# A change to a kernel

A Trainium2 kernel in raw Bass. Each change is traced through the code before it is run; then its result is given, and at the end why.

## The inputs

The reference program's inputs, by name, type and shape:

~~~text
L0_attn_x_bld: float32 [8, 512, 256]
L0_attn_Wq: float32 [256, 16, 64]
L0_attn_Wkv_down: float32 [256, 64]
L0_attn_Wk_up: float32 [64, 16, 64]
L0_attn_Wv_up: float32 [64, 16, 64]
L0_attn_Wout: float32 [16, 64, 256]
L0_ffn_gate_w: float32 [256, 16]
L0_ffn_gate_b: float32 [16]
L0_ffn_shared_wg: float32 [256, 128]
L0_ffn_shared_wu: float32 [256, 128]
L0_ffn_shared_wd: float32 [128, 256]
L0_ffn_experts_wg: float32 [16, 256, 128]
L0_ffn_experts_wu: float32 [16, 256, 128]
L0_ffn_experts_wd: float32 [16, 128, 256]
L1_attn_W_DQ: float32 [128, 16]
L1_attn_W_UQ: float32 [16, 128]
L1_attn_W_DKV: float32 [256, 16]
L1_attn_W_UKV: float32 [32, 256]
L1_attn_W_QR: float32 [64, 16]
L1_attn_W_KR: float32 [64, 16]
L1_attn_W_O: float32 [16, 16]
L1_attn_q_norm_w: float32 [16]
L1_attn_k_norm_w: float32 [16]
L1_ffn_W_fc: float32 [1024, 256]
L1_ffn_W_proj: float32 [256, 1024]
~~~

## The kernel

This version passes the check below. Parts that the changes do not touch are left out, as marked.

~~~python
from contextlib import ExitStack
import numpy as np
import concourse.bass as bass
from concourse import mybir
from concourse.alu_op_type import AluOpType as ALU
F32 = mybir.dt.float32
R32 = mybir.dt.float32r
U32 = mybir.dt.uint32
I32 = mybir.dt.int32
ACT = mybir.ActivationFunctionType
AX = mybir.AxisListType
P = 128
B, L, D = 8, 512, 256
KT = D // P
TT = L // P
NT = B * TT
H = 16
LD = 64
NPAIR = H // 2
E, I = 16, 128
NW = E + 1
HD = D // H
FF = 1024
NF = FF // P
# ... lines 25 to 42 left out
    def sb(self, name, shape, dt=F32):
        return self.ctx.enter_context(self.nc.sbuf_tensor(f"{self.stage}_{name}", shape, dt))
    def ps(self, name):
        return self.ctx.enter_context(self.nc.psum_tensor(f"{self.stage}_{name}", [P, 512], F32))
    def sem(self, name, from1=False):
        self.sems.append(self.nc.alloc_semaphore(f"{self.stage}_{name}" + ("_from1" if from1 else "")))
        return self.sems[-1]
# ... lines 50 to 52 left out
def due(value):
    return not isinstance(value, int) or value > 0
class Softmax:
    def __init__(self, S, C, ring, normed):
        self.C, self.ring, self.normed = C, ring, normed
# ... lines 58 to 119 left out
    def copy_group(self, eng, n, h, g):
# ... lines 121 to 123 left out
        if g == 1:
            eng.tensor_copy(out, src).then_inc(self.s_pt_dve, 1)
        else:
            eng.activation(out, src, ACT.Copy).then_inc(self.s_pt_act, 1)
# ... lines 128 to 154 left out
def over_batches(slot, eng, lag, ahead=1):
# ... lines 156 to 172 left out
def layer0_attention(nc, X, folded, C, A, s_const, meanwhile):
    with ExitStack() as ctx:
        S = Held(nc, ctx, "a0")
# ... lines 176 to 181 left out
        with ExitStack() as pctx:
# ... lines 183 to 197 left out
            with nc.Block() as blk:
                @blk.sync
                def _(sp):
                    sp.dma_start(wqT[:], A["wqT"]).then_inc(s_wqk, 16)
                    sp.dma_start(wkT[:], A["wkT"]).then_inc(s_wqk, 16)
                    sp.dma_start(wvT[:], A["wvT"]).then_inc(s_wvo, 16)
                    sp.dma_start(wo[:], A["wo"]).then_inc(s_wvo, 16)
                    for c in range(2):
                        sp.dma_start(wdn2[:, :, c, :], A["wdn"].rearrange("(k p) c -> p k c", p=P)
                                     ).then_inc(s_wdn, 16)
                    sp.dma_start(xT[:], A["xT"][0:1, :, :].rearrange("o (k p) t -> p (o k) t", p=P)
                                 ).then_inc(s_xT, 16)
                    sp.dma_start(C.ident[:], A["ident"]).then_inc(s_const, 16)
                    sp.dma_start(C.mask[:], A["mask"]).then_inc(s_const, 16)
                    sp.wait_ge(s_const, 32)
                    sp.wait_ge(s_wdn, 32)
                @blk.tensor
                def _(pe):
# ... lines 216 to 247 left out
                def _(act):
                    loads = [(wdq[:], A["wdq"]), (wuqT[:], A["wuqT"]),
                             (wdkv[:], A["wdkv"].rearrange("(c p) d -> p c d", p=P)),
                             (wukT[:], A["wukT"].rearrange("(c p) d -> p c d", p=P)),
                             (wuvT[:], A["wuvT"].rearrange("(c p) d -> p c d", p=P)),
                             (wkr[:], A["wkr"]), (wqr[:], A["wqr"]), (woT[:], A["woT"]),
                             (block[:], A["block"]), (qk_norm[:], A["qk_norm"]), (mean8[:], A["mean8"])]
                    for dst, src in loads:
                        act.dma_start(dst, src).then_inc(s_w1, 16)
                    for n in range(4):
                        act.wait_ge(s_qk, n + 1)
                        act.activation(wqk[:, n // 2, 512 * (n % 2):512 * (n % 2 + 1)], pqk[n % 2][:],
                                       ACT.Copy, scale=LD ** -0.5).then_inc(s_cp, 1)
                @blk.vector
                def _(dve):
                    dve.wait_ge(s_w1, 16 * 11)
                    dve.tensor_scalar(qk_norm[:, 0:1], qk_norm[:, 0:1], HD ** -0.5, None, ALU.mult
                                      ).then_inc(s_c, 1)
                    for n, to in enumerate((SQ, SK, SG)):
                        dve.wait_ge(s_p, n + 1)
                        dve.tensor_tensor(w[:, to, :], ps[n][:, 0:P], block[:], ALU.mult).then_inc(s_c, 1)
                    dve.wait_ge(s_p, 4)
                    dve.tensor_copy(vc[:], ps[3][0:HD, 0:P]).then_inc(s_vc, 1)
                    for p in range(NPAIR):
                        dve.wait_ge(s_vo, p + 1)
                        dve.tensor_copy(wvo[:, p, :], pvo[p % 2][:, 0:D]).then_inc(s_cv, 1)
                    dve.wait_ge(s_p, 5)
                    dve.tensor_tensor(w[:, SV, :], ps[0][:, 0:P], block[:], ALU.mult).then_inc(s_c, 1)
                @blk.gpsimd
                def _(pool):
                    pool.memset(C.minus_half[:], -0.5)
# ... lines 279 to 296 left out
        with nc.Block() as blk:
            @blk.sync
            def _(sp):
                def load_x(b):
                    sp.wait_ge(s_q, b * NPAIR)
                    sp.sem_inc(s_pass_sp, 1)
                    sp.wait_ge(s_v, b)
                    sp.sem_inc(s_pass_sp, 1)
                    sp.dma_start(xT[:], A["xT"][bass.ds(b, 1), :, :].rearrange(
                        "o (k p) t -> p (o k) t", p=P)).then_inc(s_xT, 16)
                def load_tokens(b):
                    sp.wait_ge(ln.s_sum, b * TT + 1)
                    sp.sem_inc(s_pass_sp, 1)
                    sp.dma_start(xtok[:], A["x"][bass.ds(b, 1), :, :].rearrange(
                        "o (t p) d -> p (o t) d", p=P)).then_inc(s_xtok, 16)
                def low_words(b, p):
                    for c in range(2):
                        sp.wait_ge(s_qlo, b * (2 * NPAIR) + 2 * p + c + 1)
                        sp.sem_inc(s_pass_sp, 1)
                        rows, to = slice(LD * c, LD * (c + 1)), slice(LD * (1 - c), LD * (2 - c))
                        sp.dma_start(qs[to, p % 2, c, :].bitcast(F32),
                                     qlow[rows, p % 2, :].bitcast(F32)).then_inc(s_qdma[p % 2][c], 16)
                def low_words_and_tokens(b):
                    for p in range(1, NPAIR):
                        low_words(b, p)
                        if p == 4:
                            load_tokens(b)
                low_words(0, 0)
                with sp.Fori(0, B - 1) as b:
                    low_words_and_tokens(b)
                    load_x(b + 1)
                    low_words(b + 1, 0)
                low_words_and_tokens(B - 1)
            @blk.tensor
            def _(pe):
# ... lines 332 to 388 left out
                def slot(b, h):
# ... lines 390 to 405 left out
            def _(act):
# ... lines 407 to 419 left out
                def slot(b, h):
# ... lines 421 to 442 left out
            def _(dve):
                def q_low(b, p):
                    for c in range(2):
                        rows = slice(LD * c, LD * (c + 1))
                        dve.wait_ge(s_qhi, b * (2 * NPAIR) + 2 * p + c + 1)
                        dve.tensor_tensor(qlow[rows, p % 2, :], ps_q[rows, :],
                                          qs[rows, p % 2, c, :].bitcast(F32),
                                          ALU.subtract).then_inc(s_qlo, 1)
                def keys(b):
                    dve.wait_ge(s_kh, b + 1)
                    dve.tensor_tensor(kl[:], ps_kv[:], kh[:].bitcast(F32), ALU.subtract
                                      ).then_inc(s_kl, 1)
                def slot(b, h):
                    more = not (isinstance(b, int) and b == B - 1)
                    sm.vector_slot(dve, b, h)
                    if h % 2 == 0 and h + 2 < H:
                        q_low(b, h // 2 + 1)
                    if h == NEXT and more:
                        q_low(b + 1, 0)
                    if h == H - 1 and more:
                        keys(b + 1)
                    for t in OUT.get(h, ()):
                        if t == 0:
                            dve.wait_ge(s_xtok, b * 16 + 16)
                        dve.wait_ge(s_out, b * TT + t + 1 + 1)
                        ln.add(dve, b, t, ps_kv[:, 0:D], xtok[:, t, :])
                    if h == H + 6:
                        ln.write(dve, b)
                keys(0)
                q_low(0, 0)
                start_at_one(dve, ln.s_sum, ln.s_x, sm.s_pt_dve)
                over_batches(slot, dve, LAG)
            @blk.gpsimd
            def _(pool):
                for b in range(B):
                    meanwhile(pool, b)
                    ln.root(pool, b)
class LayerNorm:
    def __init__(self, S, C, X, n):
        self.C, self.X, self.n = C, X, n
# ... lines 483 to 488 left out
    def add(self, dve, b, t, u, v):
        if t == 0:
            dve.wait_ge(self.s_x, b * self.n + 1)
        dve.tensor_tensor(self.res[:, t, :], u, v, ALU.add).then_inc(self.s_sum, 1)
        dve.wait_ge(self.s_sum, b * self.n + t + 1 + 1)
        self.statistics(dve, b, t)
    def statistics(self, dve, b, t):
        dve.bn_stats(self.stats[:, t, :], self.res[:, t, :]).then_inc(self.s_stat, 1)
        dve.wait_ge(self.s_stat, b * self.n + t + 1)
        dve.sem_inc(self.passed, 1)
        dve.bn_aggr(self.mv[:, t, :], self.stats[:, t, :]).then_inc(self.s_mv, 1)
    def root(self, pool, b, at=0, n=None):
        n = n or self.n
        pool.wait_ge(self.s_mv, b * n + n)
        pool.sem_inc(self.passed_pool, 1)
        rstd = self.rstd[:, at:at + n]
        pool.tensor_scalar(rstd, self.mv[:, at:at + n, 1], LN_EPS, None, ALU.add).then_inc(self.s_var, 1)
        pool.wait_ge(self.s_var, b + 1)
        pool.sem_inc(self.passed_pool, 1)
        pool.tensor_tensor(rstd, rstd, self.C.minus_half[:, 0:n], ALU.pow).then_inc(self.s_rstd, 1)
    def write(self, dve, b):
        dve.wait_ge(self.s_rstd, b + 1)
        for t in range(self.n):
            dve.tensor_scalar(self.X[:, bass.ds(b * self.n + t, 1), :].rearrange("p o d -> p (o d)"),
                              self.res[:, t, :], self.mv[:, t, 0:1], self.rstd[:, t:t + 1],
                              ALU.subtract, ALU.mult).then_inc(self.s_x, 1)
NS = 80
SLOTS = NS * P
# ... lines 517 to 523 stand in the diff
        self.tok = [S.sb(f"tok{j}", [P, GT, D]) for j in range(2)]
        self.xs = [S.sb(f"xs{j}", [P, KT, GL]) for j in range(2)]
        self.ps = [S.ps(f"ps_turn{k}") for k in range(KT)]
        self.s_tok, self.s_turn, self.s_xs = S.sem("tok"), S.sem("turn"), S.sem("xs")
        self.passed = S.sem("tok_pass")
    def fetch(self, pool, g, j):
        if not isinstance(g, int) or g >= 2:
            if due(g * KT - KT):
                pool.wait_ge(self.s_turn, g * KT - KT)
            pool.sem_inc(self.passed, 1)
        pool.tensor_copy(self.tok[j][:], self.X[:, bass.ds(g * GT, GT), :]).then_inc(self.s_tok, 1)
# ... lines 535 to 553 left out
class ExpertStore:
    def __init__(self, nc, ctx):
        S = Held(nc, ctx, "es")
        self.wgu = S.sb("wgu", [P, E, KT * 2 * I])
        self.wd = S.sb("wd", [I, E, D])
        self.shared_gu, self.shared_d = S.sb("shared_gu", [P, KT, 2, I]), S.sb("shared_d", [I, D])
        self.gate, self.bias = S.sb("gate", [P, KT, E]), S.sb("bias", [P, E])
        self.iota, self.tiota = S.sb("iota", [P, E]), S.sb("tiota", [P, NS])
# ... lines 562 to 599 stand in the diff
            ES.bias, ES.iota, ES.tiota, ES.before, ES.thr, ES.lower)
        wgu, wd = ES.shared_gu, ES.shared_d
        ones = S.sb("ones", [P, P])
        xs = S.sb("xs", [P, KT, NT * P])
        sig = S.sb("sig", [P, NT, E])
        top = S.sb("top", [P, NT, 8])
        tidx = S.sb("tidx", [P, NT, 8], U32)
        idx = S.sb("idx", [P, NT, 2])
        total = S.sb("total", [P, NT])
        hot = [S.sb(f"hot{c}", [P, NT, E]) for c in range(2)]
        count = S.sb("count", [P, NT, E])
        scan = [S.sb("scan0", [P, NT, E]), S.sb("scan1", [P, NT, E])]
        pos = S.sb("pos", [P, NT, E])
        big = S.sb("big", [P, E, 32])
        prod = S.sb("prod", [P, E, E])
        tiles, first, after = S.sb("tiles", [P, E]), S.sb("first", [P, E]), S.sb("after", [P, E])
# ... lines 616 to 621 stand in the diff
        ps_turn = [S.ps(f"ps_turn{k}") for k in range(KT)]
        ps_g = [S.ps("ps_g0"), S.ps("ps_g1")]
        ps_u = [S.ps("ps_u0"), S.ps("ps_u1")]
# ... lines 625 to 635 stand in the diff
            else:
                eng.wait_ge(s_hid_late, g - HALF + 1)
        def product(eng, g):
            eng.wait_ge(s_silu, g + 1)
            eng.wait_ge(s_lin, g + 1)
            if g >= 2:
# ... lines 642 to 660 stand in the diff
                def turn(g):
                    for k in range(KT):
                        if g >= 1:
                            pe.wait_ge(s_xs, KT * (g - 1) + k + 1)
                        for t in range(GT):
                            last = pe.transpose(ps_turn[k][:, P * t:P * (t + 1)],
                                                X[:, g * GT + t, P * k:P * (k + 1)], C.ident[:])
                        last.then_inc(s_turn, 1)
# ... lines 669 to 678 left out
                def up(g):
                    j = g % 2
                    if g >= 2:
                        pe.wait_ge(s_silu, g - 1)
                        pe.wait_ge(s_lin, g - 1)
                    else:
                        pe.wait_ge(s_biased, NG - 1 + g)
                    for c, ps in enumerate((ps_g[j], ps_u[j])):
# ... lines 687 to 689 left out
                        last.then_inc(s_gu, 1)
                def down(g):
                    need_hid(pe, g)
                    for c in range(2):
                        if g >= 1:
                            pe.wait_ge(s_kept, 2 * (g - 1) + c + 1)
                        for t in range(2):
                            last = pe.matmul(ps_d[c][:, D * t:D * (t + 1)],
                                             hid[g % 2][:, P * (2 * c + t):P * (2 * c + t + 1)], wd[:],
                                             start=True, stop=True)
                        last.then_inc(s_down, 1)
                def ranks():
                    pe.wait_ge(s_ones, 1)
                    pe.wait_ge(s_count, NG)
# ... lines 704 to 709 stand in the diff
                        turn(g + 1)
                    gate(g)
# ... lines 712 to 721 stand in the diff
                    for k in range(KT):
                        act.wait_ge(s_turn, KT * g + k + 1)
                        act.activation(xs[:, k, g * GL:(g + 1) * GL], ps_turn[k][:], ACT.Copy).then_inc(s_xs, 1)
                def squash(g):
                    act.wait_ge(s_biased, g + 1)
                    act.activation(sig[:, tiles_of(g), :], sig[:, tiles_of(g), :], ACT.Sigmoid).then_inc(s_sig, 1)
                def parts(g):
                    j = g % 2
                    if g >= 2:
                        need_hid(act, g - 2)
                    act.wait_ge(s_gu, 2 * g + 1)
                    act.activation(gact[j][:], ps_g[j][:], ACT.Silu).then_inc(s_silu, 1)
                    act.wait_ge(s_gu, 2 * g + 2)
                    act.activation(lin[j][:], ps_u[j][:], ACT.Copy).then_inc(s_lin, 1)
                def results(g):
                    for c in range(2):
                        act.wait_ge(s_down, 2 * g + c + 1)
                        act.activation(base[:, g * GT + 2 * c:g * GT + 2 * c + 2, :],
                                       ps_d[c][:].rearrange("p (t d) -> p t d", d=D), ACT.Copy).then_inc(s_kept, 1)
                for g in range(NG):
                    keep(g)
                    if g >= 1:
                        squash(g - 1)
# ... lines 745 to 753 stand in the diff
                done = [0]
                def do(ins):
                    done[0] += 1
                    ins.then_inc(s_v, 1)
                    dve.wait_ge(s_v, done[0])
                def biased(g):
                    dve.wait_ge(s_gate, g + 1)
                    dve.tensor_tensor(sig[:, tiles_of(g), :],
                                      ps_g[g % 2][:, 0:GT * E].rearrange("p (t e) -> p t e", e=E),
                                      bias[:].unsqueeze(1).to_broadcast([P, GT, E]), ALU.add).then_inc(s_biased, 1)
                def choose(g):
# ... lines 765 to 775 left out
                    for c in range(2):
                        dve.tensor_tensor(hot[c][:, at, :], iota[:].unsqueeze(1).to_broadcast([P, GT, E]),
                                          idx[:, at, c].unsqueeze(2).to_broadcast([P, GT, E]),
                                          ALU.is_equal).then_inc(s_v, 1)
# ... lines 780 to 783 left out
                dve.wait_ge(ES.s_small, ES.small)
# ... lines 785 to 804 left out
                do(dve.tensor_tensor(prod[:], tiles[:].unsqueeze(1).to_broadcast([P, E, E]), lower[:],
                                     ALU.mult))
                do(dve.tensor_reduce(first[:], prod[:], AX.X, ALU.add))
                do(dve.tensor_tensor(after[:], first[:], tiles[:], ALU.add))
                do(dve.tensor_scalar(first[:], first[:], float(P), None, ALU.mult))
                do(dve.tensor_tensor(pos[:], run[:], tot, ALU.subtract))
                do(dve.tensor_tensor(pos[:], pos[:], rank, ALU.add))
                do(dve.tensor_tensor(pos[:], pos[:], first[:].unsqueeze(1).to_broadcast([P, NT, E]), ALU.add))
# ... lines 813 to 832 stand in the diff
        z = [S.sb(f"z{r}", [P, D]) for r in range(R)]
        y = [S.sb(f"y{r}", [P, D]) for r in range(R)]
        zT = [S.sb(f"zT{r}", [P, KT, P]) for r in range(2)]
        gact = [S.sb(f"gact{r}", [P, I]) for r in range(2)]
        hid = [S.sb(f"hid{r}", [P, I]) for r in range(2)]
        hidT = [S.sb(f"hidT{r}", [I, P]) for r in range(2)]
        ps_zT, ps_gu, ps_hT, ps_y = ([S.ps(f"{n}{r}") for r in range(2)]
                                     for n in ("ps_zT", "ps_gu", "ps_hT", "ps_y"))
        s_z, s_out = [S.sem(f"z{r}") for r in range(R)], [S.sem(f"out{r}") for r in range(R)]
        s_zT, s_zTc, s_gu, s_silu, s_hid, s_hT, s_hTc, s_y, s_yc, s_pass = (
            S.sem(n) for n in ("zT", "zTc", "gu", "silu", "hid", "hT", "hTc", "y", "yc", "pass"))
        def walk(eng, slot, first=0, last=NS + 3):
            for n in range(first, R):
                slot(n, n // R, n % R)
            with eng.Fori(1, NS // R - 1) as q:
                for r in range(R):
                    slot(q * R + r, q, r)
            for n in range(NS - R, last):
                slot(n, n // R, n % R)
        def within(n, back=0):
            return not isinstance(n, int) or back <= n < NS + back
# ... lines 854 to 879 stand in the diff
                    return pe.value_load(tile_expert[0:1, bass.ds(m, 1)], min_val=0, max_val=E - 1)
                def slot(n, q, r):
                    e_down = None
                    if within(n, 3):
                        e_down = kept[r - 2] if r >= 2 else expert_of(n - 3)
                    e_up = kept[r] = expert_of(n - 1) if within(n, 1) else None
                    if within(n):
                        j = r % 2
                        pe.wait_ge(s_z[r], q * 16 + 16)
# ... lines 889 to 893 left out
                        last.then_inc(s_zT, 1)
                    if within(n, 1):
                        m, j = n - 1, (r - 1) % 2
                        pe.wait_ge(s_zTc, m + 1)
                        if due(m - 1):
                            pe.wait_ge(s_hid, m - 1)
# ... lines 900 to 903 left out
                        last.then_inc(s_gu, 1)
                    if within(n, 2):
                        m, j = n - 2, r % 2
                        pe.wait_ge(s_hid, m + 1)
                        if due(m - 1):
                            pe.wait_ge(s_hTc, m - 1)
                        pe.transpose(ps_hT[j][:, 0:P], hid[j][:], C.ident[:]).then_inc(s_hT, 1)
# ... lines 911 to 917 left out
                kept = {}
# ... lines 919 to 921 left out
            def _(act):
                def slot(n, q, r):
                    if within(n):
                        j = r % 2
                        act.wait_ge(s_zT, n + 1)
                        if due(n - 1):
                            act.wait_ge(s_gu, n - 1)
                        act.activation(zT[j][:], ps_zT[j][:, 0:D].rearrange("p (k t) -> p k t", k=KT),
                                       ACT.Copy).then_inc(s_zTc, 1)
                    if within(n, 1):
                        m, j = n - 1, (r - 1) % 2
                        act.wait_ge(s_gu, m + 1)
                        if due(m - 1):
                            act.wait_ge(s_hid, m - 1)
                        act.activation(gact[j][:], ps_gu[j][:, 0:I], ACT.Silu).then_inc(s_silu, 1)
                walk(act, slot)
            @blk.vector
            def _(dve):
                def slot(n, q, r):
                    if within(n, 1):
                        m, j = n - 1, (r - 1) % 2
                        dve.wait_ge(s_silu, m + 1)
                        if due(m - 1):
                            dve.wait_ge(s_hT, m - 1)
                        dve.tensor_tensor(hid[j][:], gact[j][:], ps_gu[j][:, I:2 * I], ALU.mult
                                          ).then_inc(s_hid, 1)
# ... lines 948 to 953 left out
                    if within(n, 3):
# ... lines 955 to 960 left out
                        elif m >= R:
                            if due(m // R * 16):
                                dve.wait_ge(s_out[rm], m // R * 16)
                        dve.tensor_copy(y[rm][:], ps_y[j][:, 0:D]).then_inc(s_yc, 1)
                    if isinstance(n, int):
                        pair = n if n < R else n - NS + 2 * R
                        if pair < 2 * R:
                            at = X[:, 2 * pair:2 * pair + 2, :]
                            dve.scalar_tensor_tensor(at, at, 2.0, base[:, 2 * pair:2 * pair + 2, :], ALU.mult,
                                                     ALU.add)
                walk(dve, slot)
def layer0_experts(nc, X, slot, weight, ES, C):
    with ExitStack() as ctx:
# ... lines 974 to 981 stand in the diff
QUAD = 4
NQ = 4
NGATHER = TT
NV = 4
NHEADS = B * H
NQUADS = NHEADS // QUAD
NFRONT = B * KT
# ... lines 989 to 993 left out
def layer1_attention(nc, X, folded, slot, weight, Y, C, A):
    bounce = nc.dram_tensor("bounce", (2, 4, P, L), F32).ap()
    with ExitStack() as ctx:
        S = Held(nc, ctx, "a1")
# ... lines 998 to 1059 left out
        with nc.Block() as blk:
            @blk.sync
            def _(sp):
                sp.wait_ge(s_clear, 2 * NQ)
                def spread(f, a):
# ... lines 1065 to 1068 left out
                    for m, when in ((2 * a, s_hi), (2 * a + 1, s_lo)):
                        sp.wait_ge(when, f * 2 + a + 1)
                        sp.dma_start(bounce[k, m], words[m][:].bitcast(F32)
                                     ).then_inc(s_wk[k] if a else s_wq[k], 16)
                def fill(u):
# ... lines 1074 to 1083 left out
                    for c in range(4):
                        rows = slice(HD * c, HD * (c + 1))
# ... lines 1086 to 1105 left out
            def _(pool):
# ... lines 1107 to 1128 left out
                def combined_root(b):
                    pool.wait_ge(s_cmv, TT * (b + 1))
                    at = crstd[:, b % 2, :]
                    pool.tensor_scalar(at, cmv[:, b % 2, :, 1], LN_EPS, None, ALU.add).then_inc(s_cvar, 1)
# ... lines 1133 to 1135 left out
                    pool.tensor_tensor(cbias[:, b % 2, :], cmv[:, b % 2, :, 0], at, ALU.mult).then_inc(s_cbias, 1)
# ... lines 1137 to 1139 left out
                def last_root(b):
                    pool.wait_ge(s_mv, TT * (b + 1))
                    at = rstd[:, b % 2, :]
                    pool.tensor_scalar(at, mv[:, b % 2, :, 1], LN_EPS, None, ALU.add).then_inc(s_var, 1)
# ... lines 1144 to 1146 left out
                    pool.tensor_tensor(bias[:, b % 2, :], mv[:, b % 2, :, 0], at, ALU.mult).then_inc(s_bias, 1)
# ... lines 1148 to 1150 left out
                def cut(m):
# ... lines 1152 to 1154 left out
                    for at, when in ((upper, 1), (lower, 2)):
                        pool.wait_ge(s_stc, st_item(m + BACK, when) + 1)
                        pool.affine_select(out=at, in_=at, pattern=[[0, 2], [1, P]], compare_op=ALU.is_ge,
                                           fill=0.0, base=0, channel_multiplier=-1).then_inc(s_cut, 1)
# ... lines 1159 to 1178 left out
            def _(pe):
# ... lines 1180 to 1320 left out
            def _(act):
# ... lines 1322 to 1423 left out
            def _(dve):
                for buf in negmax:
                    dve.memset(buf[:], 0.0)
                def low(f, a):
# ... lines 1428 to 1430 left out
                    dve.tensor_tensor(words[2 * a + 1][:], fin[a], words[2 * a][:].bitcast(F32),
                                       ALU.subtract).then_inc(s_lo, 1)
                def mix(b, t):
# ... lines 1434 to 1436 left out
                    for c in range(2):
                        dve.scalar_tensor_tensor(at, got[n % NGATHER][:, c, :], weight[:, n, c:c + 1], at,
                                                 ALU.mult, ALU.add).then_inc(s_mix, 1)
# ... lines 1440 to 1445 left out
                def means(f, a):
# ... lines 1447 to 1450 left out
                    dve.tensor_scalar(ms[:, a, :, :].rearrange("p t h -> p (t h)"),
                                      ps_a[:, at:at + TT * HH], RMS_EPS, None, ALU.add).then_inc(s_msc, 1)
                def normed(f, a):
# ... lines 1454 to 1456 left out
                    dve.scalar_tensor_tensor(fin[a], raw(f, a)[:], qk_norm[:, a:a + 1],
                                             ps_a[:], ALU.mult, ALU.mult).then_inc(s_fin, 1)
                def rotary(f):
                    dve.wait_ge(s_fin, f * 2 + 2)
                    dve.wait_ge(s_g, f + 1)
                    dve.tensor_tensor(fin[1], fin[1], ps_b[:], ALU.add).then_inc(s_kn, 1)
# ... lines 1463 to 1483 left out
                def outputs(u):
                    b, cols = u // QUAD, slice(QUAD * HD * (u % QUAD), QUAD * HD * (u % QUAD + 1))
# ... lines 1486 to 1489 left out
                    dve.tensor_tensor(part, y[:, :, :, 0:HD],
                                      recip[:].unsqueeze(3).to_broadcast([P, TT, QUAD, HD]),
                                      ALU.mult).then_inc(s_part, 1)
                    dve.wait_ge(s_part, u + 1)
                    at = X[:, b * TT:(b + 1) * TT, cols].rearrange("p t (j d) -> p t j d", d=HD)
                    dve.tensor_tensor(at, at, part, ALU.add).then_inc(s_sum, 1)
                def statistics(b, t):
# ... lines 1497 to 1500 left out
                    dve.bn_stats(stats[:, t, :], X[:, b * TT + t, :]).then_inc(s_stat, 1)
# ... lines 1502 to 1525 left out
                dve.wait_ge(s_x, B * TT)
# ... lines 1527 to 1531 left out
        for _ in range(steps):
# ... lines 1533 to 1544 left out
def layer1_ffn(nc, X, C, A):
    STEPS, BETA, THRESHOLD = 5, 0.9, 1.0
    theta = spike_thresholds(STEPS, BETA, THRESHOLD)
    with ExitStack() as ctx:
        S = Held(nc, ctx, "f1")
# ... lines 1550 to 1552 left out
        hid = [S.sb(f"hid{j}", [P, NF, GL]) for j in range(2)]
# ... lines 1554 to 1556 left out
        ps_turn = [S.ps(f"ps_turn{k}") for k in range(KT)]
        ps_h = [S.ps(f"ps_h{j}") for j in range(2)]
        ps_y = [S.ps(f"ps_y{c}") for c in range(2)]
        s_wfc0, s_wfc, s_wpj, s_turn, s_xs, s_h, s_pos, s_hid, s_y = (
            S.sem(n) for n in ("wfc0", "wfc", "wpj", "turn", "xs", "h", "pos", "hid", "y"))
        s_count, s_sum, s_stat, s_mv, s_var, s_rstd, s_x, s_store = (
            S.sem(n) for n in ("count", "sum", "stat", "mv", "var", "rstd", "x", "store"))
        with nc.Block() as blk:
            @blk.sync
            def _(sp):
                wfcT = A["wfcT"].rearrange("(k p) f -> p k f", p=P)
                for cols, sem in ((slice(0, 2 * P), s_wfc0), (slice(2 * P, FF), s_wfc)):
                    sp.dma_start(wfc[:, :, cols], wfcT[:, :, cols]).then_inc(sem, 16)
                sp.dma_start(wpj[:], A["wpjT"].rearrange("(k p) d -> p k d", p=P)).then_inc(s_wpj, 16)
                out = A["out"].rearrange("b (t p) d -> p (b t) d", p=P)
                for n in range(NC):
                    sp.wait_ge(s_x, 2 * n + 2)
                    sp.dma_start(out[:, 2 * n:2 * n + 2, :], X[:, 2 * n:2 * n + 2, :]).then_inc(s_store, 16)
                sp.wait_ge(s_store, 16 * NC)
            @blk.gpsimd
            def _(pool):
                for n in range(NC):
                    c = n % 2
                    pool.wait_ge(s_mv, 2 * n + 2)
                    if n >= 2:
                        pool.wait_ge(s_x, 2 * n - 2)
                    pool.tensor_scalar(rstd[:, c, :], mv[:, c, :, 1], LN_EPS, None, ALU.add).then_inc(s_var, 1)
                    pool.wait_ge(s_var, n + 1)
                    pool.tensor_tensor(rstd[:, c, :], rstd[:, c, :], C.minus_half[:, 0:2], ALU.pow
                                       ).then_inc(s_rstd, 1)
            @blk.tensor
            def _(pe):
# ... lines 1589 to 1607 left out
                def down(g):
                    if g == 0:
                        pe.wait_ge(s_wpj, 16)
                    pe.wait_ge(s_hid, g * NF + NF)
# ... lines 1612 to 1630 left out
            def _(act):
                def keep(g):
                    for k in range(KT):
                        act.wait_ge(s_turn, g * KT + k + 1)
                        if g >= 2:
                            act.wait_ge(s_h, (g - 2) * NF + NF)
                        act.activation(xs[g % 2][:, k, :], ps_turn[k][:], ACT.Copy).then_inc(s_xs, 1)
                keep(0)
                for g in range(NG):
                    if g == 0:
                        keep(1)
                    if g >= 2:
                        act.wait_ge(s_y, g * 2 - 2)
                    for f in range(NF):
                        n = g * NF + f
                        act.wait_ge(s_h, n + 1)
                        if n >= 2:
                            act.wait_ge(s_hid, n - 1)
                        act.activation(pos[f % 2][:], ps_h[f % 2][:], ACT.Relu).then_inc(s_pos, 1)
                        act.wait_ge(s_pos, n + 1)
                        act.activation(hid[g % 2][:, f, :], pos[f % 2][:], ACT.Square).then_inc(s_hid, 1)
                    if 1 <= g < NG - 1:
                        keep(g + 1)
            @blk.vector
            def _(dve):
                def count(n):
# ... lines 1657 to 1661 left out
                    for i in range(1, STEPS):
                        dve.wait_ge(s_count, STEPS * n + i)
                        dve.scalar_tensor_tensor(acc[c][:], ps_y[c][:], theta[i], acc[c][:], ALU.is_ge,
                                                 ALU.add).then_inc(s_count, 1)
# ... lines 1666 to 1671 left out
                    for t in range(2):
                        dve.bn_stats(stats[:, c, t, :], X[:, 2 * n + t, :]).then_inc(s_stat, 1)
# ... lines 1674 to 1678 left out
                def write(n):
                    c = n % 2
                    dve.wait_ge(s_rstd, n + 1)
                    for t in range(2):
                        at = X[:, 2 * n + t, :]
                        dve.tensor_scalar(at, at, mv[:, c, t, 0:1], rstd[:, c, t:t + 1], ALU.subtract,
                                          ALU.mult).then_inc(s_x, 1)
# ... lines 1686 to 1690 left out
def build(nc, A):
    with ExitStack() as ctx:
        C = Held(nc, ctx, "c")
        X = C.sb("X", [P, NT, D])
        C.ident, C.mask = C.sb("ident", [P, P]), C.sb("mask", [P, L])
        C.minus_half = C.sb("minus_half", [P, 2 * TT * HH])
        s_const = C.sem("const")
        slot, weight = C.sb("slot", [P, NT, 2], U32), C.sb("weight", [P, NT, 2])
        folded = C.sb("w", [P, 4, P]), C.sb("qk_norm", [P, 2]), C.sb("mean8", [P, HH])
        with ExitStack() as ectx:
            ES = ExpertStore(nc, ectx)
            layer0_attention(nc, X, folded, C, A, s_const, lambda pool, b: ES.part(pool, A, b))
            layer0_experts(nc, X, slot, weight, ES, C)
            Y = ES.Y
        layer1_attention(nc, X, folded, slot, weight, Y, C, A)
        layer1_ffn(nc, X, C, A)
def shape_constants():
    f32 = np.float32
    after = np.arange(P)[None, :] > np.arange(P)[:, None]
    mask = np.zeros((P, L), f32)
    mask[:, L - P:] = np.where(after, f32(MASKED), f32(0))
    heads = np.kron(np.eye(HH), np.ones((HD, HD))).astype(f32)
# ... lines 1713 to 1718 stand in the diff
    }
def laid_out(i):
    a0, f0, a1, f1 = "L0_attn_", "L0_ffn_", "L1_attn_", "L1_ffn_"
    eight = lambda a: np.tile(a, (1, HH))
    out = {
        "x": i[a0 + "x_bld"], "xT": i[a0 + "x_bld"].transpose(0, 2, 1),
        "wqT": i[a0 + "Wq"].transpose(2, 1, 0), "wkT": i[a0 + "Wk_up"].transpose(2, 1, 0),
        "wvT": i[a0 + "Wv_up"].transpose(2, 1, 0), "wo": i[a0 + "Wout"].transpose(1, 0, 2),
# ... lines 1727 to 1734 left out
        "qk_norm": np.stack([np.tile(i[a1 + "q_norm_w"], HH), np.tile(i[a1 + "k_norm_w"], HH)], 1),
# ... lines 1736 to 1738 left out
def kernel(**inputs):
# ... lines 1740 to 1743 left out
    A = {k: nc.dram_tensor(f"in_{k}", v.shape, mybir.dt.from_np(v.dtype), kind="ExternalInput").ap()
         for k, v in arrays.items()}
    A["out"] = nc.dram_tensor("out", (B, L, D), F32, kind="ExternalOutput").ap()
# ... lines 1747 to 1749 left out
~~~

## The check

Each version is built for the chip and then run in the instruction-level simulator with its race detector on. The run must end, and the outputs must be finite and agree with the reference within bounds. A version can fail by a data race, a semaphore race, a deadlock, NaN or inf, wrong values, a read of memory that it has not written, or a refusal by the build. The simulator fills memory that was never written with NaN and refuses most reads of bytes that still belong to an earlier tile.

## Change 1, to the kernel above

~~~diff
--- before.py
+++ after.py
@@ -517,7 +517,11 @@
 GT = 4
 GL = GT * P
 NG = NT // GT
-NZ = 16
+MIDDLE = NT * P // 2
+SHARED = 8
+NRING = 2
+WHOLE = 12582912.0
+INVERT = {1: (0, 1, 2, 3), 2: (4, 5), 3: (6, 7)}
 class Features:
     def __init__(self, S, C, X):
         self.C, self.X = C, X
@@ -562,38 +566,32 @@
         self.before = S.sb("before", [P, P])
         self.thr = S.sb("thr", [P, 32])
         self.lower = S.sb("lower", [P, E, E])
-        self.zero = S.sb("zero", [P, D])
-        self.s_w, self.s_small, self.s_z, self.s_zero = (S.sem(n) for n in ("w", "small", "z", "zero"))
-        self.Z = nc.dram_tensor("slot_in", (SLOTS, D), F32).ap()
+        self.cols, self.token = S.sb("cols", [P, P]), S.sb("token", [P, NT])
+        self.s_w, self.s_small = S.sem("w"), S.sem("small")
+        self.rows = nc.dram_tensor("token_rows", (NT * P, D), F32).ap()
         self.Y = nc.dram_tensor("slot_out", (SLOTS, D), F32).ap()
     def part(self, pool, A, b):
         if b == 0:
-            pool.memset(self.zero[:], 0.0).then_inc(self.s_zero, 1)
             small = [(self.gate[:], A["gate_w"].rearrange("(k p) e -> p k e", p=P)),
                      (self.shared_gu[:, :, 0, :], A["swg"].rearrange("(k p) i -> p k i", p=P)),
                      (self.shared_gu[:, :, 1, :], A["swu"].rearrange("(k p) i -> p k i", p=P)),
                      (self.shared_d[:], A["swd"]), (self.bias[:], A["gate_b"]),
                      (self.iota[:], A["iota"]), (self.tiota[:], A["tiota"]),
                      (self.before[:], A["before"]), (self.thr[:], A["thr"]),
+                     (self.cols[:], A["cols"]), (self.token[:], A["token"]),
                      (self.lower[:], A["lower"])]
             for dst, src in small:
                 pool.dma_start(dst, src).then_inc(self.s_small, 16)
             self.small = 16 * len(small)
-            pool.wait_ge(self.s_zero, 1)
         wgu = self.wgu[:].rearrange("p e (k c i) -> p e k c i", k=KT, c=2)
         for e in range(b * E // B, (b + 1) * E // B):
             for c, src in enumerate(("ewg", "ewu")):
                 pool.dma_start(wgu[:, e, :, c, :], A[src][e].rearrange("(k p) i -> p k i", p=P)
                                ).then_inc(self.s_w, 16)
             pool.dma_start(self.wd[:, e, :], A["ewd"][e]).then_inc(self.s_w, 16)
-        for n in range(b * NZ // B, (b + 1) * NZ // B):
-            rows = self.Z[bass.ts(n, SLOTS // NZ), :].rearrange("(a p) d -> p a d", p=P)
-            pool.dma_start(rows, self.zero[:].unsqueeze(1).to_broadcast([P, NS // NZ, D])
-                           ).then_inc(self.s_z, 16)
     def ready(self, eng):
         eng.wait_ge(self.s_w, 16 * 3 * E)
-        eng.wait_ge(self.s_z, 16 * NZ)
-def route_and_share(nc, X, base, slot, weight, tile_expert, C, ES):
+def route_and_share(nc, X, base, slot, weight, tile_expert, source, C, ES):
     with ExitStack() as ctx:
         S = Held(nc, ctx, "mr")
         bias, iota, tiota, before, thr, lower = (
@@ -616,6 +614,9 @@
         cmp = S.sb("cmp", [P, NS, E])
         te = S.sb("te", [P, NS])
         slotf = S.sb("slotf", [P, NT, 2])
+        tile_of, within = S.sb("tile_of", [P, NT, 2]), S.sb("within", [P, NT, 2])
+        row_hot = [S.sb(f"row_hot{j}", [P, GT * 2, P], R32) for j in range(NRING)]
+        tile_hot = [S.sb(f"tile_hot{j}", [P, GT * 2, NS], R32) for j in range(NRING)]
         gact = [S.sb(f"gact{j}", [I, GL]) for j in range(2)]
         lin = [S.sb(f"lin{j}", [I, GL]) for j in range(2)]
         hid = [S.sb(f"hid{j}", [I, GL]) for j in range(2)]
@@ -625,11 +626,14 @@
         ps_d = [S.ps("ps_d0"), S.ps("ps_d1")]
         s_turn, s_xs, s_gate, s_biased, s_sig = (S.sem(n) for n in ("turn", "xs", "gate", "biased", "sig"))
         s_ones, s_v, s_count, s_rank, s_slot = (S.sem(n) for n in ("ones", "v", "count", "rank", "slot"))
-        s_gu, s_silu, s_lin, s_hid, s_hid_late, s_down, s_kept, s_scatter = (
-            S.sem(n) for n in ("gu", "silu", "lin", "hid", "hid_late", "down", "kept", "scatter"))
+        s_gu, s_silu, s_lin, s_hid, s_hid_late, s_down, s_kept = (
+            S.sem(n) for n in ("gu", "silu", "lin", "hid", "hid_late", "down", "kept"))
+        s_rows, s_within, s_row_hot, s_row_hot2, s_tile_hot, s_inv = (
+            S.sem(n) for n in ("rows", "within", "row_hot", "row_hot2", "tile_hot", "inv"))
         def tiles_of(g):
             return slice(g * GT, (g + 1) * GT)
-        HALF = NG // 2
+        HALF = 4
+        PAIRS = GT * 2
         def need_hid(eng, g):
             if g < HALF:
                 eng.wait_ge(s_hid, g + 1)
@@ -642,19 +646,33 @@
                 eng.wait_ge(s_down, 2 * (g - 1))
             eng.tensor_tensor(hid[g % 2][:], gact[g % 2][:], lin[g % 2][:], ALU.mult
                               ).then_inc(s_hid if g < HALF else s_hid_late, 1)
+        def rows_hot(eng, g, when):
+            if g >= NRING:
+                eng.wait_ge(s_inv, g - NRING + 1)
+            eng.tensor_tensor(row_hot[g % NRING][:], ES.cols[:].unsqueeze(1).to_broadcast([P, PAIRS, P]),
+                              within[:, tiles_of(g), :].rearrange("p t c -> p (t c)").unsqueeze(2)
+                              .to_broadcast([P, PAIRS, P]), ALU.is_equal).then_inc(when, 1)
+        def rows_hot_by_pair(eng, g, when):
+            if g >= NRING:
+                eng.wait_ge(s_inv, g - NRING + 1)
+            for k in range(PAIRS):
+                last = eng.tensor_scalar(row_hot[g % NRING][:, k, :], ES.cols[:],
+                                         within[:, g * GT + k // 2, k % 2:k % 2 + 1], None, ALU.is_equal)
+            last.then_inc(when, 1)
         with nc.Block() as blk:
+            @blk.sync
+            def _(sp):
+                rows = ES.rows.rearrange("(t p) d -> p t d", p=P)
+                for g in range(NG):
+                    sp.dma_start(rows[:, tiles_of(g), :], X[:, tiles_of(g), :]).then_inc(s_rows, 16)
+                sp.wait_ge(s_rows, 16 * NG)
             @blk.gpsimd
             def _(pool):
                 for g in range(HALF):
                     product(pool, g)
-                ES.ready(pool)
-                pool.wait_ge(s_slot, 1)
-                for t in range(NT):
-                    for c in range(2):
-                        pool.indirect_dma_start(
-                            ES.Z, bass.IndirectOffsetOnAxis(slot[:, t, c:c + 1], 0), X[:, t, :], None
-                        ).then_inc(s_scatter, 16)
-                pool.wait_ge(s_scatter, 16 * 2 * NT)
+                pool.wait_ge(s_within, 1)
+                for g in range(1, NG, 2):
+                    rows_hot_by_pair(pool, g, s_row_hot2)
             @blk.tensor
             def _(pe):
                 pe.wait_ge(ES.s_small, ES.small)
@@ -704,6 +722,14 @@
                     flat = count[:].rearrange("p t e -> p (t e)")
                     pe.matmul(ps_turn[0][:], ones[:], flat, start=True, stop=True)
                     pe.matmul(ps_turn[1][:], before[:], flat, start=True, stop=True).then_inc(s_rank, 1)
+                def invert(g):
+                    j = g % NRING
+                    pe.wait_ge(s_tile_hot, g + 1)
+                    pe.wait_ge(s_row_hot2 if g % 2 else s_row_hot, g // 2 + 1)
+                    for k in range(PAIRS):
+                        last = pe.matmul(ps_turn[0][:, 0:NS], row_hot[j][:, k, :], tile_hot[j][:, k, :],
+                                         start=g == 0 and k == 0, stop=g == NG - 1 and k == PAIRS - 1)
+                    last.then_inc(s_inv, 1)
                 turn(0)
                 for g in range(NG):
                     if g + 1 < NG:
@@ -712,10 +738,12 @@
                 up(0)
                 ranks()
                 up(1)
-                for g in range(NG):
+                for g in range(SHARED):
                     down(g)
-                    if g + 2 < NG:
+                    if g + 2 < SHARED:
                         up(g + 2)
+                    for h in INVERT.get(g, ()):
+                        invert(h)
             @blk.scalar
             def _(act):
                 def keep(g):
@@ -745,9 +773,9 @@
                 squash(NG - 1)
                 parts(0)
                 parts(1)
-                for g in range(NG):
+                for g in range(SHARED):
                     results(g)
-                    if g + 2 < NG:
+                    if g + 2 < SHARED:
                         parts(g + 2)
             @blk.vector
             def _(dve):
@@ -813,20 +841,39 @@
                 for c in range(2):
                     do(dve.tensor_tensor(hot[c][:], hot[c][:], pos[:], ALU.mult))
                     do(dve.tensor_reduce(slotf[:, :, c], hot[c][:], AX.X, ALU.add))
-                dve.tensor_copy(slot[:], slotf[:]).then_inc(s_slot, 1)
+                do(dve.tensor_scalar(within[:], slotf[:], (P - 1) / 2, 1.0 / P, ALU.subtract, ALU.mult))
+                do(dve.tensor_scalar(within[:], within[:], WHOLE, None, ALU.add))
+                do(dve.tensor_scalar(tile_of[:], within[:], WHOLE, None, ALU.subtract))
+                dve.scalar_tensor_tensor(within[:], tile_of[:], -float(P), slotf[:], ALU.mult, ALU.add
+                                         ).then_inc(s_within, 1)
+                dve.wait_ge(s_within, 1)
+                for g in range(NG):
+                    if g % 2 == 0:
+                        rows_hot(dve, g, s_row_hot)
+                    if g >= NRING:
+                        dve.wait_ge(s_inv, g - NRING + 1)
+                    for k in range(PAIRS):
+                        t, c = g * GT + k // 2, k % 2
+                        last = dve.tensor_scalar(tile_hot[g % NRING][:, k, :], tiota[:], tile_of[:, t, c:c + 1],
+                                                 ES.token[:, t:t + 1], ALU.is_equal, ALU.mult)
+                    last.then_inc(s_tile_hot, 1)
+                do(dve.tensor_copy(slot[:], slotf[:]))
                 do(dve.tensor_tensor(cmp[:], tiota[:].unsqueeze(2).to_broadcast([P, NS, E]),
                                      after[:].unsqueeze(1).to_broadcast([P, NS, E]), ALU.is_ge))
                 do(dve.tensor_reduce(te[:], cmp[:], AX.X, ALU.add))
                 do(dve.tensor_scalar(te[:], te[:], float(E - 1), None, ALU.min))
                 do(dve.tensor_copy(tile_expert[:], te[0:1, :]))
+                dve.wait_ge(s_inv, NG)
+                do(dve.tensor_scalar(te[:], ps_turn[0][:, 0:NS], float(MIDDLE), None, ALU.add))
+                do(dve.tensor_copy(source[:], te[:]))
                 do(dve.tensor_tensor(total[:], top[:, :, 0], top[:, :, 1], ALU.add))
                 do(dve.reciprocal(total[:], total[:]))
                 do(dve.tensor_tensor(weight[:], top[:, :, 0:2],
                                      total[:].unsqueeze(2).to_broadcast([P, NT, 2]), ALU.mult))
-                for g in range(HALF, NG):
+                for g in range(HALF, SHARED):
                     product(dve, g)
-def experts(nc, X, base, tile_expert, C, ES):
-    Z, Y, wgu, wd = ES.Z, ES.Y, ES.wgu, ES.wd
+def experts(nc, X, base, tile_expert, source, C, ES):
+    Y, wgu, wd = ES.Y, ES.wgu, ES.wd
     with ExitStack() as ctx:
         S = Held(nc, ctx, "m3")
         R, AHEAD = 8, 4
@@ -854,26 +901,24 @@
         with nc.Block() as blk:
             @blk.sync
             def _(sp):
-                def load(n, q, r):
-                    if due(n - R + 1):
-                        sp.wait_ge(s_zT, n - R + 1)
-                    if not isinstance(n, int) or n >= R:
-                        sp.sem_inc(s_pass, 1)
-                    sp.dma_start(z[r][:], Z[bass.ds(n * P, P), :]).then_inc(s_z[r], 16)
                 def slot(n, q, r):
-                    if not isinstance(n, int) or n + AHEAD < NS:
-                        load(n + AHEAD, q + (r + AHEAD) // R, (r + AHEAD) % R)
                     if within(n, AHEAD):
                         m = n - AHEAD
                         sp.wait_ge(s_yc, m + 1)
                         sp.sem_inc(s_pass, 1)
                         sp.dma_start(Y[bass.ds(m * P, P), :], y[(r - AHEAD) % R][:]
                                      ).then_inc(s_out[(r - AHEAD) % R], 16)
-                for n in range(AHEAD):
-                    load(n, 0, n)
                 walk(sp, slot, last=NS + AHEAD)
                 for r in range(R):
                     sp.wait_ge(s_out[r], NS // R * 16)
+            @blk.gpsimd
+            def _(pool):
+                for n in range(NS):
+                    if n >= R:
+                        pool.wait_ge(s_zT, n - R + 1)
+                    pool.indirect_dma_start(z[n % R][:], None, ES.rows,
+                                            bass.IndirectOffsetOnAxis(source[:, n:n + 1], 0)
+                                            ).then_inc(s_z[n % R], 16)
             @blk.tensor
             def _(pe):
                 def expert_of(m):
@@ -974,8 +1019,9 @@
         S = Held(nc, ctx, "m")
         base = S.sb("base", [P, NT, D])
         tile_expert = S.sb("tile_expert", [1, NS], U32)
-        route_and_share(nc, X, base, slot, weight, tile_expert, C, ES)
-        experts(nc, X, base, tile_expert, C, ES)
+        source = S.sb("source", [P, NS], U32)
+        route_and_share(nc, X, base, slot, weight, tile_expert, source, C, ES)
+        experts(nc, X, base, tile_expert, source, C, ES)
 HH = 8
 SQ, SK, SV, SG = range(4)
 HV = 32
@@ -1713,6 +1759,7 @@
     rows = lambda a: np.ascontiguousarray(np.broadcast_to(np.asarray(a, f32), (P,) + np.shape(a)))
     return {
         "ident": np.eye(P, dtype=f32), "mask": mask, "before": after.astype(f32),
+        "cols": rows(np.arange(P)), "token": np.add.outer(np.arange(P), P * np.arange(NT) - MIDDLE).astype(f32),
         "iota": rows(np.arange(E)), "tiota": rows(np.arange(NS)), "thr": rows(P * np.arange(NT)),
         "lower": rows(np.tril(np.ones((E, E)), -1)), "block": heads,
         "mean8": np.ascontiguousarray(heads[:, ::HD] / f32(HD)),
~~~

### Trace

1. Hunks in order.
 - Constants: `NZ` goes; `MIDDLE` = 2048, `SHARED` = 8, `NRING` = 2, `WHOLE`, `INVERT` arrive.
 - `ExpertStore`: `zero`, `Z`, `s_z`, `s_zero` go; `cols`, `token`, DRAM `rows` arrive; `ready` waits on `s_w` only.
 - `route_and_share` buffers: `tile_of`, `within`, `row_hot[2]`, `tile_hot[2]`; semaphores `s_rows`, `s_within`, `s_row_hot`, `s_row_hot2`, `s_tile_hot`, `s_inv`.
 - Its blocks: a sync queue copies X to `rows`; pool loses `ES.ready(pool)` and the scatter and gains odd row masks; PE gains `invert` in bank `ps_turn[0]`; DVE gains the split of slots, the masks and `source`.
 - `experts`: loads of `Z` on sync become gathers from `rows` on pool.
 - `layer0_experts`: allocates `source`. Constants: `cols`, `token`.

2. Arithmetic of the split. Slot 128t+w gives (slot - 63.5)/128 = t + (w - 63.5)/128, at most 0.496 from t. Adding 12582912 (1.5 × 2^23), where fp32 spacing is 1, rounds to t; subtracting gives `tile_of` = t, and -128t + slot gives w. Each step goes through `do`, which waits on `s_v`; the last uses `s_within` and a wait. Read-after-write on DVE is covered.

3. Inversion. `row_hot` is [token, pair, w] and `tile_hot` is [token, pair, tile], holding token - 2048 at the matching tile. The matmul is lhsT.T @ rhs by the Trainium skill's TensorE page, so entry [w, tile] sums to token - 2048. Values span -2048..2047, at most 11 significant bits, so even a shortened float32r mantissa should hold them. One nonzero term per slot keeps the sum exact. Adding 2048 gives a row 0..4095. An empty slot sums to 0 and yields row 2048, finite and in bounds; no token points at its output. `rows` is `(t p)` ordered, matching `token` = p + 128t - 2048.

4. PSUM group in `ps_turn[0]`. `start` is true only for g=0, k=0. Does another group open in that bank? Between inverts PE issues `down` and `up`, into `ps_d`, `ps_g`, `ps_u`, which are other tensors; `turn` and `ranks` are earlier in program order. Does DVE still need the rank sums there? `pos` used `tot` and `rank` before `s_within`, each under `do`; `invert(0)` waits `s_tile_hot` >= 1, after them. DVE reads the result after `dve.wait_ge(s_inv, NG)`, that is 8. No bank conflict.

5. Rings. Even g uses `row_hot[0]`, written by DVE; odd g uses `row_hot[1]`, written by pool. At g=2 DVE waits `s_inv` >= 1, invert 0 finished. At g=3 pool waits `s_inv` >= 2; at g=7, 6. `tile_hot` waits the same numbers. PE waits `s_row_hot` 1,2,3,4 for g=0,2,4,6 and `s_row_hot2` 1..4 for odd g. Only the eighth mask instruction increments. DVE and Pool have strict FIFO queues (Pool per Q7 core), and the semaphore of a Pool instruction needs all eight cores, each having finished its earlier share. That closes it.

6. Deadlock? PE runs up(0), ranks, up(1), down(0), up(2), down(1), up(3), then invert 0..3. Pool must finish products 0..3 before its masks. product(3) needs `s_silu` 4, `s_lin` 4 and `s_down` 4; up(3) and down(1) precede the inverts, and parts(3) follows results(1), which needs `s_down` 4. Pool proceeds. DVE masks 0 and 1 need no invert; mask 2 needs invert 0, which needs only mask 0. Then down(2), up(4), invert 4 and 5, down(3), up(5), invert 6 and 7: `need_hid` asks `s_hid` 3 and 4, both from pool. down(4) needs `s_hid_late` 1 from DVE, after `s_inv` 8, and all inverts are issued by then. product(4) asks `s_down` 6, from down(2). No cycle.

7. First writers. `cols` and `token` are in `small`, so `ES.small` is 192; DVE waits it at `dve.wait_ge(ES.s_small, ES.small)`, and pool reads `cols` after `s_within`, which follows that. `source` is written under `do`. `te` is reused only after `tile_expert` has been copied. `rows` is complete at `sp.wait_ge(s_rows, 16 * NG)` (128) inside the block before `experts`. X is only read there; its rewrite by DVE comes in the next block.

8. Gathers. For n=0..7 no wait; n=8 waits `s_zT` >= 1, n=79 waits 72: the transposes of tile n-8 are done. PE waited `s_z[r]` before those, so two gathers on one semaphore are never both in flight. Totals are 10 × 16 per ring, matching `q*16+16`. The indirect DMA is on GpSimd, as the DMA page requires. The stores keep their own `s_yc` wait, so dropping `load` takes no ordering from them.

9. Operands. GpSimd touches only SBUF. DVE `tile_hot` takes two pointer scalars, both fp32, which the VectorE page requires to match. `te` reads one PSUM tensor. Matmul output is 80 fp32 columns, in one bank; both operands are float32r.

10. Space in bytes per partition at the routing stage.
 - C: 32768 + 512 + 2048 + 256 + 256 + 256 + 2048 + 8 + 32 = 38184.
 - ES: 32768 + 16384 + 2048 + 1024 + 128 + 64 + 64 + 320 + 512 + 128 + 1024 + 512 + 128 = 55104.
 - m: 32768 + 320 + 320 = 33408.
 - mr without the new buffers: 512 + 32768 + 2048 + 1024 + 1024 + 256 + 128 + 4096 + 2048 + 4096 + 2048 + 2048 + 1024 + 192 + 5120 + 320 + 256 + 12288 = 71296.
 - New in mr: 512 + 8192 + 5120 = 13824.
 The total is 211816 against about 208 KiB. It fits by about 1,000 bytes; rounding the 8-byte `qk_norm` up costs tens. Tight but inside. The attention stage shrinks by 384 from ES.

11. Removed waits. `ES.ready(pool)` also covered `s_w`, the 48 loads of `wgu` and `wd`. Who waits for them now? No printed line calls `ready`, yet the method is kept and trimmed to exactly the `s_w` wait. The consumer is PE in `experts`; the three lines between `kept = {}` and `def _(act)` are left out, and they must hold the PE walk and the scalar decorator, leaving room for one more statement. The deciding line is unseen. If no such wait exists, PE would read `wgu` with no wait of its own on `s_w`. This remains the open point, and no printed line settles it.

12. `s_slot` loses its increment and its only printed waiter together; `s_scatter` and `s_z` go with theirs. No stranded wait appears.

13. Weighing. Values, rings, group flags, order of the three engines and space all close. The riskiest new access is PE's read of the ring masks, closed by `pe.wait_ge(s_tile_hot, g + 1)` with the row-mask wait. The residual doubts are the unseen wait for expert weights and the margin of about 1,000 bytes. The forecast is a pass.

Verdict before the run: it passes the check (chance of passing: 66 in 100).

### Result

The version passed the check. It also gave the right result on a Trainium2 chip.

## Why change 1 passed

A near version was refused by the build:

~~~text
AssertionError: tensor_tensor on nc.gpsimd: is_equal with in0 dt.float32, in1 dt.float32 and out dt.float32r has no Pool-engine datapath: with a floating-point out the Pool engine runs only pow, or add, subtract and mult on floating-point inputs (neuron-cc: NCC_IBIR766 "the Pool engine only supports pow/add/subtract/mult for float TensorTensor", or NCC_IXCG966 / NCC_IXCG083 when in0 is a 32- or 64-bit integer); use nc.vector.tensor_tensor
  line 1016, in layer0_experts: route_and_share(nc, X, base, slot, weight, tile_expert, source, C, ES)
  line 662, in route_and_share: @blk.gpsimd
  line 668, in _: rows_hot(pool, g, s_row_hot2)
[cut]
~~~

From that version to this one:

~~~diff
--- before.py
+++ after.py
@@ -653,4 +653,11 @@
                               within[:, tiles_of(g), :].rearrange("p t c -> p (t c)").unsqueeze(2)
                               .to_broadcast([P, PAIRS, P]), ALU.is_equal).then_inc(when, 1)
+        def rows_hot_by_pair(eng, g, when):
+            if g >= NRING:
+                eng.wait_ge(s_inv, g - NRING + 1)
+            for k in range(PAIRS):
+                last = eng.tensor_scalar(row_hot[g % NRING][:, k, :], ES.cols[:],
+                                         within[:, g * GT + k // 2, k % 2:k % 2 + 1], None, ALU.is_equal)
+            last.then_inc(when, 1)
         with nc.Block() as blk:
             @blk.sync
@@ -666,5 +673,5 @@
                 pool.wait_ge(s_within, 1)
                 for g in range(1, NG, 2):
-                    rows_hot(pool, g, s_row_hot2)
+                    rows_hot_by_pair(pool, g, s_row_hot2)
             @blk.tensor
             def _(pe):
~~~

The easiest place to break was the mask work handed to Pool, where `row_hot` is float32r and the compare is `ALU.is_equal`. The near version called `rows_hot(pool, g, s_row_hot2)`, one `eng.tensor_tensor(...)` over `[P, PAIRS, P]`. The build refused it: `is_equal` with float32 inputs and a float32r output "has no Pool-engine datapath", since a Pool tensor_tensor with a floating-point output runs only pow, or add, subtract and mult on floating-point inputs. That rule comes from the message.

The versions differ only in the new helper and its call. `rows_hot_by_pair` issues eight `eng.tensor_scalar` instructions per group, each comparing `ES.cols[:]` with the pointer scalar `within[:, g * GT + k // 2, k % 2:k % 2 + 1]`. The pass shows that the build accepts this form on Pool. DVE keeps the `tensor_tensor` form for even groups.

The split keeps the handoff sound: `last.then_inc(when, 1)` increments once per group after the eighth compare, and PE waits with `pe.wait_ge(s_row_hot2 if g % 2 else s_row_hot, g // 2 + 1)`. Reuse is held by `eng.wait_ge(s_inv, g - NRING + 1)`. Values stay exact because each slot's sum has at most one nonzero term; an empty slot sums to 0 and gives row 2048.

The trace in hindsight. The forecast was right, but the trace passed over the deciding point. Step 9 says "GpSimd touches only SBUF", which is true, yet it never asks whether Pool can run `is_equal` into float32r; nothing in the trace closes that.

Step 5 is false in "Only the eighth mask instruction increments": that holds for `rows_hot_by_pair` and the `tile_hot` loop, but `rows_hot` on DVE is one instruction, which increments itself. Its waits still hold. Step 3 overstates "One nonzero term per slot": the term of token 2048 is 0, since `token` holds the number less `MIDDLE`, and an empty slot has no nonzero term. At most one nonzero term per slot is enough for an exact sum.

Recounted, the waits of steps 5, 6 and 8 and the 211816 bytes in step 10 agree with the code. Step 11 rested on left-out lines: the possible unordered read of `wgu` is settled by the clean race-detector run, so the passing version does not have that fault. Step 4 leaned on left-out definitions of `tot` and `rank`.

To carry over. When elementwise work is moved to Pool, check the ALU operation together with the instruction form and output dtype: here a floating-point `is_equal` was refused as tensor_tensor and accepted as tensor_scalar with a pointer scalar.
